# A change to a kernel

A Trainium2 kernel in raw Bass. Each change is traced through the code before it is run; then its result is given, and at the end why.

## The inputs

From the reference program:

~~~python
kernel_name = 'mk_conv_preact_d2_conv_nchw192_r2_4ca40f'
~~~

The reference program's inputs, by name, type and shape:

~~~text
x: float32 [4, 96, 128, 128]
L0_conv_ln_w: float32 [96]
L0_conv_ln_b: float32 [96]
L0_conv_q_w: float32 [96, 96]
L0_conv_q_dw: float32 [96, 1, 3, 3]
L0_conv_kv_w: float32 [48, 96]
L0_conv_kv_dw: float32 [48, 1, 3, 3]
L0_conv_proj_w: float32 [96, 96]
L0_conv_temperature: float32 [8, 1, 1]
L1_conv_w1: float32 [96, 96, 1, 1]
L1_conv_w3: float32 [96, 96, 3, 3]
L1_conv_w5: float32 [96, 96, 5, 5]
L1_conv_wd: float32 [96, 96, 3, 3]
L1_conv_wf: float32 [96, 384, 1, 1]
~~~

## The kernel

This version passes the check below. Parts that the changes do not touch are left out, as marked.

~~~python
from contextlib import ExitStack
import concourse.bass as bass
from concourse import mybir
def build_program(nc, x, ln_w, ln_b, q_w, q_dw, kv_w, kv_dw, proj_w, temperature, w1, w3, w5, wd, wf, out):
    f32, f16, i32 = mybir.dt.float32, mybir.dt.float16, mybir.dt.int32
    ALU = mybir.AluOpType
    ACT = mybir.ActivationFunctionType
    AX = mybir.AxisListType
    B, C, H, W = x.shape
    P = 128
    HEADS, GROUPS = 8, 32
    CG = C // GROUPS
    KV = kv_w.shape[0]
    KC = KV // 2
    HD = C // HEADS
    CO = C + KV
# ... lines 17 to 19 left out
    BANK = 512
    AR = BANK // W
    AT = H // AR
    AD = 4
    NP = CO + C
# ... lines 25 to 28 left out
    GR = 8
    GS = H // GR
    VP = 32
    SR = 8
    SS = H // SR
# ... lines 34 to 36 left out
    XP = 2
    XL = SR * W // BANK
    YSCALE = 64.0
    WTOP = 4096.0
    KIND_TAPS = (2, 3, 3)
    KIND_AT = (0, 2, 5)
    TERMS = (((1, None), (3, None)), ((0, None), (2, 1), (4, 3)), ((0, 1), (2, 3), (4, None)))
    FOLD = [t for kind in TERMS for t in kind]
# ... lines 45 to 58 left out
    TWO_ROWS = [(0, True), (2, True), (4, False), (5, True), (7, False)]
# ... lines 60 to 67 left out
    NLOW = len(TWO_ROWS) + 16
    ctx = ExitStack()
    with ctx:
        def sb(name, shape, dt=f32):
            return ctx.enter_context(nc.sbuf_tensor(name, shape, dt))
        START = 4
        counted = []
        def sem(name):
            counted.append(ctx.enter_context(nc.semaphore(name)))
            return counted[-1]
        def plain_sem(name):
            return ctx.enter_context(nc.semaphore(name))
# ... lines 80 to 88 stand in the diff
        ident = sb("ident", [P, P])
        center = sb("center", [C, C])
        gmean = sb("gmean", [C, C])
        pT = sb("pT", [C, C])
        cbias = sb("cbias", [P, CO])
        stats = sb("stats", [C, AT, 6])
        small = sb("small", [P, 64])
        edge = sb("edge", [C, 4, SS])
        emask = sb("emask", [C, 2, SS])
        vr = sb("vr", [P, AD, AR])
        sd = sb("sd", [P, AD, AR])
# ... lines 100 to 111 stand in the diff
        vs = work[:, 6040:6040 + 2 * GR * VP].rearrange("p (i r c) -> p i r c", i=2, r=GR)
        Qf = Q[:, :, :].rearrange("p c h -> p (c h)")
        halfs = lambda k: Qf[:, k * HALF:(k + 1) * HALF].bitcast(f16)
        hi = [halfs(i) for i in range(2)]
# ... lines 116 to 118 left out
        y2 = Qf[0:C, 7 * HALF:7 * HALF + SI * WP].rearrange("p (r w) -> p r w", w=WP)
        rsum = Qf[0:C, 7 * HALF + SI * WP:7 * HALF + (SI + ROWS[0]) * WP].rearrange("p (r w) -> p r w", w=WP)
        assert 7 * HALF + (SI + ROWS[0]) * WP <= CO * H
        csum = work[0:C, 0:SI * COLS[0]].rearrange("p (r w) -> p r w", w=COLS[0])
        rcsum = work[0:C, SI * COLS[0]:(SI + ROWS[0]) * COLS[0]].rearrange("p (r w) -> p r w", w=COLS[0])
        ob = work[0:C, 1920:1920 + SR * W]
        mid = [work[0:C, 4000 + i * OUTS:4000 + (i + 1) * OUTS] for i in range(3)]
# ... lines 126 to 130 left out
        def plain_views(t):
            grid = y2.rearrange("p (k s) (j c) -> p c s k j", s=2, c=2)
            return [(both(t[0:C], 1 + c), grid[:, c]) for c in range(2)]
        def sum_views(t):
            grid = rsum.rearrange("p k (j c) -> p c k j", c=2)
            return [(part_view(t[0:C], (0, 1 + c)), grid[:, c]) for c in range(2)] + \
                   [(both(t[0:C], 0), csum.rearrange("p (k s) j -> p s k j", s=2)), (part_view(t[0:C], (0, 0)), rcsum)]
        raw5 = Qf[0:C, 0:2400]
        raw3 = Qf[0:C, 2400:2400 + 864]
        rawd = Qf[0:C, 3264:3264 + 864]
# ... lines 141 to 150 stand in the diff
        wT = Qf[0:C, 9000:9000 + CO]
        wTs = Qf[0:C, 9150:9150 + CO]
        lnbb = Qf[0:C, 9300:9300 + P]
        res = Qf[:, 9500:9500 + 3 * 43].rearrange("p (k i) -> p k i", k=3)
        onesr = Qf[0:1, 9700:9700 + P]
# ... lines 156 to 162 stand in the diff
        s_x = pair("rows_loaded")
# ... lines 164 to 169 stand in the diff
        s_y1 = sem("normed_tile")
        s_pa = sem("projected_tile")
        s_sq = sem("squared_tile")
        s_vr = sem("variance_sum")
        s_sd = sem("deviation_of_tile")
        s_rr = sem("rstd_of_tile")
        s_sqrt = sem("square_roots")
        s_pq = sem("scaled_tile")
        s_q = sem("stored_tile")
        s_T = sem("band_matrices")
        s_dw = sem("depthwise_chunk")
        s_qd = sem("stored_chunk")
        s_S = pair("gram_strip")
        s_vs = pair("value_strip")
        s_g = pair("gram_products")
        s_vt = pair("value_transposed")
# ... lines 186 to 192 stand in the diff
        s_h = sem("high_parts")
        s_l = sem("low_parts")
        s_ext = pair("parts_placed")
        EXT = 8 * 16
        NPLACES = 24
        s_cv = sem("convolved_part")
        s_m0 = sem("shared_part_copied")
        s_mid = sem("partial_outputs")
        s_res = sem("residual_added")
        s_out = sem("output_written")
# ... lines 203 to 213 stand in the diff
                self.s, self.base, self.n = s, base, 0
            def done(self, ins):
                ins.then_inc(self.s, 1)
                self.n += 1
            def value(self):
                return self.base + self.n
        @block.sync
        def _(sync):
            loads = [
# ... lines 223 to 230 left out
                (col(TEMP), bass.AP(tensor=temperature.tensor, offset=0, ap=[[1, HEADS], [0, HD], [1, 1]])),
                (rawdw[:, 0:3 * C, :].rearrange("p m d -> p (m d)"),
                 bass.AP(tensor=q_dw.tensor, offset=0, ap=[[0, P], [1, 9 * C]])),
                (rawdw[:, 3 * C:3 * CO, :].rearrange("p m d -> p (m d)"),
                 bass.AP(tensor=kv_dw.tensor, offset=0, ap=[[0, P], [1, 9 * KV]])),
            ]
            for s_ in counted:
                sync.sem_inc(s_, START)
            for dst, src in loads:
                sync.dma_start(dst, src).then_inc(s_w, 16)
            assert len(loads) == NLOADS
            def load_rows(image, m):
                sync.dma_start(X[:, bass.ds(m * SR * W + XP * W, SR * W)] if not isinstance(m, int) else
                               X[:, (m * SR + XP) * W:((m + 1) * SR + XP) * W],
# ... lines 245 to 251 stand in the diff
                    for ct in range(2):
                        q = 2 * row + ct
                        places.append((wp[32 * q:32 * q + 32, k, :], wh[64:C, rt + row, ct, :]))
            for ck in (1, 2):
                for q in range(3):
                    at = len(TWO_ROWS) + 8 * (ck - 1)
                    places.append((wp[32 * q:32 * q + 32, at:at + 8, :], wh[64:C, :, KIND_AT[ck] + q, :]))
            for dst, src in places:
                sync.dma_start(dst, src).then_inc(s_wt, 16)
            assert len(places) == NPLACES
            def place_low(b, m, i):
                sync.wait_ge(s_h, (b * SS + m) * 6 + 6 + START)
                sync.dma_start(hi2[i][0:C, 0:PART_END], hi[i][0:C, 0:PART_END]).then_inc(s_ext[i], 16)
                sync.wait_ge(s_l, (b * SS + m) * 6 + 6 + START)
# ... lines 266 to 269 left out
                for dst, channel, shift, start, end in copies:
                    sync.dma_start(dst[:, start:end], low[channel:channel + 32, start + shift:end + shift]).then_inc(s_ext[i], 16)
            with sync.Fori(0, B) as b:
                place_low(b, 0, 0)
                place_low(b, 1, 1)
                for m in range(SS):
                    i = m % 2
                    with sync.If(b < B - 1):
                        sync.wait_ge(s_res, b * SS + m + 1 + START)
                        sync.wait_ge(s_y2, (b * SS + min(m + 1, SS - 1) + 1) * 3 + START)
                        load_rows(bass.ds((b + 1) % B, 1), m)
                    sync.wait_ge(s_mid, (b * SS + m + 1) * SV + START)
                    sync.dma_start(out[bass.ds(b, 1), :, m * SR:(m + 1) * SR, :].rearrange("o c h w -> (o c) (h w)"),
                                   ob).then_inc(s_out, 16)
                    if m < SS - 2:
                        place_low(b, m + 2, i)
            sync.wait_ge(s_out, B * SS * 16 + START)
        @block.gpsimd
        def _(pool):
            n = [0]
            def link(ins):
                n[0] += 1
                ins.then_inc(s_pool0, 1)
                pool.wait_ge(s_pool0, n[0])
# ... lines 294 to 296 left out
            link(pool.memset(center[:], -1.0 / C))
            link(pool.affine_select(out=center[:], in_=center[:], compare_op=ALU.not_equal, fill=1.0 - 1.0 / C, base=0,
# ... lines 299 to 310 left out
            link(pool.memset(res, 0.0))
            link(pool.affine_select(out=res, in_=res, compare_op=ALU.not_equal, fill=1.0, base=0,
# ... lines 313 to 321 left out
            link(pool.memset(emask[:, 1, SS - 1:SS], 0.0))
            link(pool.memset(onesr, 1.0))
            link(pool.memset(X[:, 0:XP * W], 0.0))
# ... lines 325 to 336 stand in the diff
        @block.tensor
        def _(pe):
            setup = Steps(s_pt)
            mm, tr = nc.tensor.matmul, nc.tensor.transpose
            idc = ident[0:C, 0:C]
            pe.wait_ge(s_w, NLOADS * 16)
            pe.wait_ge(s_pool0, NPOOL)
            setup.done(tr(ps[0:C, 0, 0:C], qw, idc))
            setup.done(tr(ps[0:C, 0, C:CO], kvw, ident[0:KV, 0:KV]))
# ... lines 346 to 356 stand in the diff
                    terms.append((k3[:, :, (dy - 1) * 3 + dx - 1], 1))
                if dy % 2 == 0 and dx % 2 == 0:
                    terms.append((kd[:, :, dy // 2 * 3 + dx // 2], 3))
                if t == TAPS // 2:
                    terms.append((raw1, 0))
                for m, (w, br) in enumerate(terms):
                    last = mm(ps[0:C, (4 + t // 5) % 8, t % 5 * C:(t % 5 + 1) * C], w, wfT[:, br, :],
                              start=m == 0, stop=m == len(terms) - 1)
                if t % 5 == 4:
# ... lines 366 to 374 stand in the diff
                pe.wait_ge(s_st, first + N_VG + START)
                st.done(mm(ps[0:C, 7, 0:1], gmean[:], col(VG), start=True, stop=True))
            with pe.Fori(0, B) as b:
                st = Steps(s_pst, b * NPST)
                group_means(st, b * NST)
                with pe.Fori(0, AT // AD) as t4:
                    for i in range(AD):
                        n = b * AT + t4 * AD + i
                        pe.wait_ge(s_y1, n + 1 + START)
                        pe.wait_ge(s_pq, n + 1 - AD + START)
                        for r in range(AR):
                            last = mm(ps[:, 2 * i + r // 2, r % 2 * 256:r % 2 * 256 + NP], y1[:, i, r * W:(r + 1) * W],
                                      proj[:], start=True, stop=True)
                        last.then_inc(s_pa, 1)
                with pe.Fori(0, DK // 2) as k2:
                    for i in range(2):
                        n = b * DK + k2 * 2 + i
                        pe.wait_ge(s_q, (b + 1) * AT + START)
# ... lines 393 to 401 left out
                def gram(g2, first):
                    for i in range(2):
# ... lines 404 to 408 left out
                        last.then_inc(s_g[i], 1)
# ... lines 410 to 416 left out
                with pe.Fori(1, GS // 2) as g2:
                    gram(g2, False)
                pe.wait_ge(s_st, b * NST + N_SCALED + START)
                st.done(tr(ps[0:QK, 3, 0:QK], att[0:QK, P:P + QK], ident[0:QK, 0:QK]))
                pe.wait_ge(s_st, b * NST + N_ATT + START)
                st.done(mm(ps[:, 3, 0:C], att[0:C, 3 * P:4 * P], pT[:], start=True, stop=True))
                with pe.Fori(0, AT // 2) as t2:
                    for i in range(2):
                        for j in range(2):
                            pe.wait_ge(s_vc[j], (b + 1) * (GS // 2) + START)
                        pe.wait_ge(s_st, b * NST + N_MBLK + START)
                        pe.wait_ge(s_x1[i], b * (AT // 2) + t2 + START)
                        for j in range(AR):
# ... lines 430 to 436 stand in the diff
                        m = b * SS + m2 * 2 + i
                        for q, part in enumerate(TIME):
                            rk, ck = part
# ... lines 440 to 442 left out
                            for r_ in range(KIND_TAPS[rk]):
                                for c_ in range(KIND_TAPS[ck]):
                                    rt, ct = KIND_AT[rk] + r_, KIND_AT[ck] + c_
                                    steps.append((wh[:, rt, ct, :], window(h, r_, c_)))
                                    steps.append((wl[:, rt, ct, :], window(h2, r_, c_)))
# ... lines 448 to 453 stand in the diff
                            elif q == 1:
                                pe.wait_ge(s_mid, m * SV + START)
                            elif q == 8:
                                pe.wait_ge(s_mid, m * SV + 2 + START)
                            for k, (w, src) in enumerate(steps):
                                last = mm(ps[0:C, PSBANK[part], 0:OUTS], w, src, start=k == 0, stop=k == len(steps) - 1)
                            last.then_inc(s_cv, 1)
# ... lines 461 to 466 stand in the diff
            with act.Fori(0, B) as b:
                deviation(b * NPST + 2)
                act.wait_ge(s_st, b * NST + N_AFF + START)
                def normed(t, i):
                    act.wait_ge(s_pa, b * AT + t + 1 - AD + START)
                    act.activation(y1[:, i, :], X[:, bass.ds(t * BANK + XP * W, BANK)], ACT.Identity,
                                   bias=col(SBI), scale=col(SA)).then_inc(s_y1, 1)
                def squares(t, i):
                    act.wait_ge(s_pa, b * AT + t + 1 + START)
                    act.wait_ge(s_vr, b * AT + t - 1 + START)
                    act.activation(sq[:, i % 2], ps[:, 2 * i:2 * i + 2, :].rearrange("p b (r c) -> p (b r) c", r=2)[:, :, CO:NP],
                                   ACT.Square, scale=float(C) ** -0.5).then_inc(s_sq, 1)
                def deviations(t, i):
                    act.wait_ge(s_vr, b * AT + t + 1 + START)
                    act.activation(sd[:, i, :], vr[:, i, :], ACT.Sqrt, bias=epsc[:]).then_inc(s_sd, 1)
                with act.Fori(0, 1) as t4:
# ... lines 483 to 492 left out
                with act.Fori(0, DK // 2) as k2:
                    for i in range(2):
                        act.wait_ge(s_dw, b * DK + k2 * 2 + i + 1 + START)
                        act.activation(Q[:, bass.ds((k2 * 2 + i) * DC, DC), :].rearrange("p (k c) h -> p k (c h)", k=2),
                                       ps[:, 4 + 2 * i:6 + 2 * i, 0:3 * H], ACT.Copy).then_inc(s_qd, 1)
                act.wait_ge(s_qd, (b + 1) * DK + START)
                with act.Fori(0, GS // 2) as g2:
                    n = b * (GS // 2) + g2
                    for i in range(2):
                        act.wait_ge(s_vt[i], n + START)
                        act.activation(vs[:, i, :, 0:KC], Q[:, QK:CO, bass.ds((g2 * 2 + i) * GR, GR)].rearrange("p c r -> p r c"),
                                       ACT.Copy).then_inc(s_vs[i], 1)
                    for i in range(2):
                        act.wait_ge(s_vt[i], n + 1 + START)
                        act.activation(vT[:, bass.ds((g2 * 2 + i) * 2 * P, 2 * P)], ps[:, 1 + i, 0:2 * P], ACT.Copy).then_inc(s_vc[i], 1)
                act.wait_ge(s_st, b * NST + N_DIAG + START)
                act.activation(col(DIAG, QK), col(DIAG, QK), ACT.Sqrt).then_inc(s_sqrt, 1)
# ... lines 510 to 515 stand in the diff
                    n = b * SS + m
                    act.wait_ge(s_sum, n * 2 + START)
                    act.wait_ge(s_l, n * 6 + START)
                    for lo_, hi_, bias, scale in ((0, 2, edge[:, 1, bass.ds(m, 1)], edge[:, 0, bass.ds(m, 1)]),
                                                  (2, SI - 2, col(SBI), col(SA)),
                                                  (SI - 2, SI, edge[:, 3, bass.ds(m, 1)], edge[:, 2, bass.ds(m, 1)])):
                        act.activation(y2[:, lo_:hi_, 2:2 + W],
                                       X[:, bass.ds(m * SR * W + lo_ * W, (hi_ - lo_) * W)].rearrange("p (r w) -> p r w", w=W),
                                       ACT.Identity, bias=bias, scale=scale).then_inc(s_y2, 1)
# ... lines 525 to 527 left out
                    for dst, src in plain_views(hi[i]):
                        act.activation(dst, src, ACT.Copy).then_inc(s_h, 1)
                    act.wait_ge(s_sum, n * 2 + 2 + START)
                    for dst, src in sum_views(hi[i]):
                        act.activation(dst, src, ACT.Copy).then_inc(s_h, 1)
                def shared(m, q, dst):
                    act.wait_ge(s_cv, (b * SS + m) * 9 + q + 1 + START)
                    act.wait_ge(s_mid, (b * SS + m) * SV + START)
                    act.activation(dst, ps[0:C, PSBANK[TIME[q]], 0:OUTS], ACT.Copy, scale=col(OSC)).then_inc(s_m0, 1)
                prepare(0, 0, False)
                prepare(1, 1, False)
                with act.Fori(0, SS // 2 - 1) as m2:
                    for i in range(2):
                        shared(m2 * 2 + i, 0, mid[0])
                        prepare(m2 * 2 + 2 + i, i, True)
                for i in range(2):
                    shared(SS - 2 + i, 0, mid[0])
        @block.vector
        def _(dve):
            v = nc.vector
            setup = Steps(s_dv)
            def link(steps, ins):
                steps.done(ins)
                dve.wait_ge(steps.s, steps.value())
            dve.wait_ge(s_w, NLOADS * 16)
# ... lines 553 to 608 stand in the diff
                link(st, v.bn_aggr(small[0:C, MEAN:MEAN + 2], stats[:].rearrange("p t s -> p (t s)")))
                dve.wait_ge(s_pst, pst + 1 + START)
                link(st, v.tensor_copy(col(MG), ps[0:C, 7, 0:1]))
                link(st, v.tensor_tensor(col(DEV), col(MEAN), col(MG), ALU.subtract))
                link(st, v.scalar_tensor_tensor(col(VG), col(DEV), col(DEV), col(VAR), ALU.mult, ALU.add))
                dve.wait_ge(s_sqrt, root + START)
# ... lines 615 to 631 stand in the diff
                def scaled(t, i):
                    n = b * AT + t
                    dve.wait_ge(s_sd, n + 1 + START)
                    v.reciprocal(rr[:, i, :], sd[:, i, :]).then_inc(s_rr, 1)
                    dve.wait_ge(s_rr, n + 1 + START)
                    dve.wait_ge(s_q, n - 1 + START)
                    v.tensor_tensor(pq[:, i % 2], ps[:, 2 * i:2 * i + 2, :].rearrange("p b (r c) -> p (b r) c", r=2)[:, :, 0:CO],
                                    rr[:, i, :].unsqueeze(2).broadcast_to([P, AR, CO]), ALU.mult).then_inc(s_pq, 1)
                variances(0, 0)
                with dve.Fori(0, AT // AD - 1) as t4:
# ... lines 642 to 644 left out
                for i in range(AD):
                    if i < AD - 1:
                        variances(AT - AD + i + 1, i + 1)
                    scaled(AT - AD + i, i)
                with dve.Fori(0, DK // 2) as k2:
                    for i in range(2):
                        dve.wait_ge(s_dw, b * DK + k2 * 2 + i - 1 + START)
                        dve.wait_ge(s_out, b * SS * 16 + START)
                        taps = V[:, :, bass.ds((k2 * 2 + i) * DM, DM)].rearrange("p j m -> p m j").unsqueeze(2)
                        mask = band[:].rearrange("p (i j) -> p i j", j=3).unsqueeze(1)
                        v.tensor_tensor(T[:, i].rearrange("p m (i j) -> p m i j", j=3),
                                        taps.broadcast_to([P, DM, BW // 3, 3]), mask.broadcast_to([P, DM, BW // 3, 3]),
                                        ALU.mult).then_inc(s_T, 1)
                dve.wait_ge(s_qd, (b + 1) * DK + START)
                v.memset(vs[:, :, :, KC:VP], 0.0)
                with dve.Fori(0, GS // 2) as g2:
# ... lines 661 to 670 stand in the diff
                link(st, v.tensor_scalar(col(DIAG, QK), col(DIAG, QK), 1e-24, None, ALU.max))
                dve.wait_ge(s_sqrt, b * 3 + 2 + START)
                link(st, v.reciprocal(col(RN, QK), col(DIAG, QK)))
                link(st, v.tensor_scalar(att[0:QK, P:P + QK], att[0:QK, 0:QK], col(RN, QK), None, ALU.mult))
                dve.wait_ge(s_pst, b * NPST + 3 + START)
                logits = att[0:C, 2 * P:2 * P + KC]
                link(st, v.tensor_scalar(logits, ps[0:C, 3, C:QK], col(RN), col(TEMP), ALU.mult, ALU.mult))
                link(st, v.tensor_tensor(logits, logits, amask[:], ALU.add))
                link(st, v.tensor_reduce(col(NMX), logits, AX.X, ALU.max, negate=True))
                dve.wait_ge(s_exp, b + 1 + START)
                link(st, v.reciprocal(col(RDEN), col(DEN)))
                link(st, v.tensor_scalar(att[0:C, 3 * P:4 * P].rearrange("p (j c) -> p j c", j=4)[:, :, 0:KC],
                                         att[0:C, 2 * P + 32:2 * P + 32 + KC].unsqueeze(1).broadcast_to([C, 4, KC]),
                                         col(RDEN), None, ALU.mult))
                dve.wait_ge(s_pst, b * NPST + 4 + START)
                for j in range(AR):
                    st.done(v.tensor_copy(mblk[VP * j:VP * (j + 1), j, :], ps[VP * j:VP * (j + 1), 3, 0:C]))
                with dve.Fori(0, AT // 2) as t2:
                    n = b * (AT // 2) + t2
                    for i in range(2):
# ... lines 691 to 701 stand in the diff
                for k in range(4):
                    st.done(v.tensor_scalar(edge[:, k, :], emask[:, k // 2, :], col(SA if k % 2 == 0 else SBI), None, ALU.mult))
                assert st.n == NST, st.n
                def sums(m):
                    n = b * SS + m
                    dve.wait_ge(s_y2, n * 3 + 3 + START)
                    dve.wait_ge(s_h, n * 6 + START)
                    v.tensor_tensor(rsum, y2[:, 1:SI - 1:2, :], y2[:, 2:SI:2, :], ALU.add).then_inc(s_rs, 1)
                    v.tensor_tensor(csum, y2[:, :, 1:WP - 1:2], y2[:, :, 2:WP:2], ALU.add).then_inc(s_sum, 1)
                    dve.wait_ge(s_rs, n + 1 + START)
                    v.tensor_tensor(rcsum, rsum[:, :, 1:WP - 1:2], rsum[:, :, 2:WP:2], ALU.add).then_inc(s_sum, 1)
                def lows(m, i, m2):
                    n = b * SS + m
                    dve.wait_ge(s_ext[1 - i], (b * (SS // 2) + m2) * EXT + START)
                    dve.wait_ge(s_sum, n * 2 + 2 + START)
                    views = zip(plain_views(low) + sum_views(low), plain_views(hi[i]) + sum_views(hi[i]))
                    for k, ((dst, src), (high, _)) in enumerate(views):
                        dve.wait_ge(s_h, n * 6 + k + 1 + START)
                        v.tensor_tensor(dst, src, high, ALU.subtract).then_inc(s_l, 1)
                def partial(m):
# ... lines 722 to 725 left out
                    for c in range(2):
                        dve.wait_ge(s_cv, n * 9 + 2 + c + START)
                        v.scalar_tensor_tensor(mid[1 + c], bank(1 + c), col(OSC), mid[0], ALU.mult, ALU.add).then_inc(s_mid, 1)
                    dve.wait_ge(s_mid, n * SV + 2 + START)
                    dve.wait_ge(s_out, n * 16 + START)
                    for s_ in range(2):
                        dve.wait_ge(s_cv, n * 9 + 4 + s_ + START)
                        for c in range(2):
                            v.scalar_tensor_tensor(quarter[:, s_, c], bank(3 + s_).rearrange("p (k j) -> p k j", j=HC), col(OSC),
                                                   mid[1 + c].rearrange("p (k j) -> p k j", j=HC),
                                                   ALU.mult, ALU.add).then_inc(s_mid, 1)
                def final(m):
                    n = b * SS + m
                    quarter = ob.rearrange("p (k s j c) -> p s c k j", s=2, j=HC, c=2)
                    dve.wait_ge(s_res, n + 1 + START)
                    for s_ in range(2):
                        for c in range(2):
                            q = 5 + 2 * s_ + c
                            dve.wait_ge(s_cv, n * 9 + q + 1 + START)
                            v.scalar_tensor_tensor(quarter[:, s_, c], ps[0:C, PSBANK[TIME[q]], 0:OUTS].rearrange("p (k j) -> p k j", j=HC),
                                                   col(OSC), quarter[:, s_, c], ALU.mult, ALU.add).then_inc(s_mid, 1)
                def next_statistics(m, i, count):
                    with dve.If(b < B - 1):
                        dve.wait_ge(s_x[i], ((b + 1) * (SS // 2) + count) * 16 + START)
                        statistics(m)
                def unit_pair(m2, first):
                    for i in range(2):
                        m = m2 * 2 + i
                        partial(m)
                        sums(m + 2)
                        if not (first and i == 0):
                            next_statistics(m - 1, 1 - i, m2 + i)
                        final(m)
                        lows(m + 2, i, m2 + 1 + i)
# ... lines 760 to 764 left out
                with dve.Fori(1, SS // 2 - 1) as m2:
                    unit_pair(m2, False)
                for i in range(2):
                    m = SS - 2 + i
# ... lines 769 to 790 left out
~~~

## The check

Each version is built for the chip and then run in the instruction-level simulator with its race detector on. The run must end, and the outputs must be finite and agree with the reference within bounds. A version can fail by a data race, a semaphore race, a deadlock, NaN or inf, wrong values, a read of memory that it has not written, or a refusal by the build. The simulator fills memory that was never written with NaN and refuses most reads of bytes that still belong to an earlier tile. The race detector takes semaphore waits and drains, with what follows from them, as order. Queue order serves between TensorE's matmuls and transposes, except in the row-tile case below; on another engine it does not order a compute instruction's write after an earlier compute instruction's read, whatever the distance. It also counts as data races, when nothing orders them, two engines on one PSUM bank and 32-partition quadrant, reads included; two matmuls from different row tiles of one tiling mode into one bank and quadrant; and two Pool instructions in which different Q7 cores both read or both write the same 16 partitions, the cores being counted from each operand's start partition. A wait on an engine's compute instruction covers its earlier compute instructions. Most reads of SBUF or PSUM bytes last written under another tensor's name are refused, padding included.

## Change 1, to the kernel above

~~~diff
--- before.py
+++ after.py
@@ -80,9 +80,14 @@
         X = sb("X", [C, (H + 2 * XP) * W])
         Q = sb("Q", [P, CO, H])
         work = sb("work", [P, 6592])
-        wh = sb("wh", [P, 8, 8, C], f16)
-        wl = sb("wl", [P, 8, 8, C], f16)
-        wp = sb("wp", [P, NLOW, C], f16)
+        W16 = sb("W16", [P, (2 * 64 + NLOW) * C], f16)
+        taps16 = lambda k: W16[:, k * 64 * C:(k + 1) * 64 * C].rearrange("p (r x c) -> p r x c", r=8, x=8)
+        wh = taps16(0)
+        wl = taps16(1)
+        wp = W16[:, 2 * 64 * C:].rearrange("p (n c) -> p n c", c=C)
+        W32 = W16[0:C].bitcast(f32)
+        FOLDED_AT = (2 * 64 + NLOW) * C // 2 - 5 * 5 * C
+        folded = W32[:, FOLDED_AT:].rearrange("p (y n) -> p y n", y=5)
         proj = sb("proj", [C, NP])
         V = sb("V", [P, 3, 3 * CO])
         band = sb("band", [P, BW])
@@ -100,12 +105,14 @@
         rr = sb("rr", [P, AD, AR])
         epsc = sb("epsc", [P, 1])
         amask = sb("amask", [C, KC])
+        tsums = sb("tsums", [C, 4, AT // 2])
         ps = ctx.enter_context(nc.psum_tensor("ps", [P, 8, BANK], f32))
         sq = work[:, 0:2 * AR * C].rearrange("p (i r c) -> p i r c", i=2, r=AR)
         pq = work[:, 768:768 + 2 * AR * CO].rearrange("p (i r c) -> p i r c", i=2, r=AR)
         y1 = work[0:C, 4000:4000 + AD * BANK].rearrange("p (i n) -> p i n", i=AD)
         att = work[:, 0:4 * P]
         mblk = work[:, 4 * P:4 * P + 4 * C].rearrange("p (j c) -> p j c", j=4)
+        junk = [work[0:C, a:a + BANK] for a in (900, 900 + BANK)]
         T = work[:, 1940:1940 + 2 * DM * BW].rearrange("p (i m x) -> p i m x", i=2, m=DM)
         vT = work[:, 1940:1940 + AT * P]
         S = work[:, 0:2 * GR * QK].rearrange("p (i r c) -> p i r c", i=2, r=GR)
@@ -141,10 +148,10 @@
         raw1 = Qf[0:C, 4128:4128 + 96]
         rawf = Qf[0:C, 4224:4224 + 384]
         wfT = Qf[0:C, 4608:4608 + 384].rearrange("p (b c) -> p b c", b=4)
-        folded = Qf[0:C, 4992:4992 + 2400]
         rawdw = Qf[:, 7392:7392 + 9 * CO].rearrange("p (m d) -> p m d", d=3)
-        rfold = Qf[0:C, 9900:9900 + 8 * 5 * C].rearrange("p (r x c) -> p r x c", r=8, x=5)
-        fast = Qf[0:C, 0:64 * C].rearrange("p (r x c) -> p r x c", r=8, x=8)
+        turned = Qf[:, 5000:5000 + 3 * CO]
+        rdiff = work[0:C, 0:4 * 5 * C].rearrange("p (k x c) -> p k x c", k=4, x=5)
+        fastrow = [W32[:, a:a + 8 * C].rearrange("p (x c) -> p x c", x=8) for a in (3 * 4 * C, 64 * C)]
         qw = Qf[0:C, 8700:8700 + 96]
         kvw = Qf[0:KV, 8796:8796 + 96]
         pw = Qf[0:C, 8892:8892 + 96]
@@ -156,7 +163,7 @@
         def col(i, n=C):
             return small[0:n, i:i + 1]
         LNW, LNB, TEMP, MEAN, VAR, MG, DEV, VG, RSTD, SA, SBI, AMAX, POW, WSC, OSC, DIAG, RN, NMX, DEN, RDEN, RES0 = range(21)
-        RT, GMAX = 24, 25
+        GMAX, FMAX = 25, 26
         def pair(name):
             return [sem(name + "0"), sem(name + "1")]
         s_w = plain_sem("weights_loaded")
@@ -164,6 +171,10 @@
         s_pool0 = plain_sem("constants_made")
         s_pt = plain_sem("setup_products")
         s_dv = plain_sem("setup_vector_steps")
+        s_fold = plain_sem("setup_scalar_steps")
+        s_fmax = plain_sem("largest_folded_weights")
+        s_V = plain_sem("depthwise_taps_turned")
+        s_split = plain_sem("weight_split_steps")
         s_st = sem("image_vector_steps")
         s_pst = sem("image_products")
         s_exp = sem("softmax_exponentials")
@@ -186,7 +197,8 @@
         s_vc = pair("value_copied")
         s_o = pair("attention_tile")
         s_x1 = pair("x1_tile")
-        s_bn = sem("x1_statistics")
+        s_bn = sem("tile_statistics")
+        s_xs = sem("x1_tile_sums")
         s_y2 = sem("normed_rows")
         s_rs = sem("row_sums")
         s_sum = sem("all_sums")
@@ -203,11 +215,15 @@
         SV = 10
         s_wt = plain_sem("weights_placed")
         NLOADS = 13
-        N_AMAX, N_SPLIT = 30, 40
+        N_RES, N_AMAX, N_GMAX, N_WSC = 7, 8, 10, 14
+        N_COPIES = 4
+        N_TURNED = 3 * (3 + 2)
+        N_SPLIT = 4 + 8 * (8 + 2) + 1
         NPOOL = 22
         N_MEAN, N_VG, N_AFF = 1, 4, 7
         N_DIAG, N_SCALED, N_NMX, N_ATT, N_MBLK = (N_AFF + k for k in (4, 6, 9, 11, 15))
-        NST, NPST = N_MBLK + N_AFF + 4, 6
+        N_TILES = N_MBLK + 5
+        NST, NPST = N_TILES + N_AFF + 4, 6
         block = ctx.enter_context(nc.Block())
         class Steps:
             def __init__(self, s, base=0):
@@ -245,7 +261,7 @@
                                x[image, :, m * SR:(m + 1) * SR, :].rearrange("o c h w -> (o c) (h w)")).then_inc(s_x[m % 2], 16)
             for m in range(SS):
                 load_rows(slice(0, 1), m)
-            sync.wait_ge(s_dv, N_SPLIT)
+            sync.wait_ge(s_split, N_SPLIT)
             places = [(wh[C:P], wh[0:32]), (wl[C:P], wh[32:64])]
             for k, (rt, second) in enumerate(TWO_ROWS):
                 for row in range(1 + second):
@@ -325,12 +341,56 @@
             link(pool.memset(X[:, (XP + H) * W:], 0.0))
             link(pool.memset(epsc[:], EPS))
             assert n[0] == NPOOL
+            pool.wait_ge(s_w, NLOADS * 16)
+            pool.wait_ge(s_dv, N_RES)
+            turning = Steps(s_V)
+            for j in range(3):
+                for d in range(3):
+                    at = RES0 + (d + j - 1) % 3
+                    turn = small[:, at:at + 1]
+                    product = turned if d else V[:, j, :]
+                    turning.done(pool.tensor_scalar(product, rawdw[:, :, d], turn, None, ALU.mult))
+                    pool.wait_ge(s_V, turning.value())
+                    if d:
+                        turning.done(pool.tensor_tensor(V[:, j, :], V[:, j, :], turned, ALU.add))
+                        pool.wait_ge(s_V, turning.value())
+            assert turning.n == N_TURNED
+            def split_weights():
+                split = Steps(s_split)
+                def step(ins):
+                    split.done(ins)
+                    pool.wait_ge(s_split, split.value())
+                pool.wait_ge(s_fold, N_COPIES + 5)
+                rows = {}
+                for t, (plus, minus) in enumerate(FOLD):
+                    if minus is None:
+                        rows[t] = folded[:, plus].rearrange("p (x c) -> p x c", x=5)
+                for k, t in enumerate(t for t in range(8) if t not in rows):
+                    plus, minus = FOLD[t]
+                    rows[t] = rdiff[:, k]
+                    step(pool.tensor_tensor(rdiff[:, k].rearrange("p x c -> p (x c)"), folded[:, plus], folded[:, minus],
+                                            ALU.subtract))
+                plain = [t for t in range(8) if FOLD[t][1] is None]
+                for k, t in enumerate(plain + [t for t in range(8) if t not in plain]):
+                    fast = fastrow[k // 4]
+                    for ct, (plus, minus) in enumerate(FOLD):
+                        if minus is None:
+                            step(pool.tensor_copy(fast[:, ct], rows[t][:, plus]))
+                        else:
+                            step(pool.tensor_tensor(fast[:, ct], rows[t][:, plus], rows[t][:, minus], ALU.subtract))
+                    step(pool.tensor_copy(wh[0:C, t], fast))
+                    step(pool.tensor_tensor(wl[0:C, t], fast, wh[0:C, t], ALU.subtract))
+                step(pool.memset(wp.rearrange("p n c -> p (n c)"), 0.0))
+                assert split.n == N_SPLIT
             with pool.Fori(0, B) as b:
                 with pool.Fori(0, AT // 2) as t2:
                     for i in range(2):
                         pool.wait_ge(s_pq, b * AT + t2 * 2 + i + 1 + START)
                         pool.tensor_tensor(Q[:, :, bass.ds((t2 * 2 + i) * AR, AR)].rearrange("p c r -> p r c"), pq[:, i],
                                            cbias[:].unsqueeze(1).broadcast_to([P, AR, CO]), ALU.add).then_inc(s_q, 1)
+                with pool.If(b < 1):
+                    pool.wait_ge(s_q, AT + START)
+                    split_weights()
                 with pool.Fori(0, SS) as m:
                     pool.wait_ge(s_mid, (b * SS + m) * SV + 6 + START)
                     pool.tensor_tensor(ob, ob, X[:, bass.ds(m * SR * W + XP * W, SR * W)], ALU.add).then_inc(s_res, 1)
@@ -346,11 +406,13 @@
             setup.done(tr(ps[0:C, 0, CO:NP], pw, idc))
             for k in range(4):
                 setup.done(tr(ps[0:C, 1, k * C:(k + 1) * C], rawf[:, k * C:(k + 1) * C], idc))
-            pe.wait_ge(s_dv, 5)
+            pe.wait_ge(s_dv, 4)
             setup.done(mm(ps[0:C, 2, 0:CO], center[:], wTs, start=True, stop=True))
             setup.done(mm(ps[:, 3, 0:CO], lnbb, wT, start=True, stop=True))
             k3, k5, kd = (a.rearrange("m (c t) -> m c t", c=C) for a in (raw3, raw5, rawd))
             for t in range(TAPS):
+                if t == 20:
+                    pe.wait_ge(s_fold, 1)
                 dy, dx = divmod(t, 5)
                 terms = [(k5[:, :, t], 2)]
                 if 1 <= dy <= 3 and 1 <= dx <= 3:
@@ -366,9 +428,9 @@
                     setup.done(last)
             pe.wait_ge(s_dv, N_AMAX)
             setup.done(tr(ps[0:1, 1, 0:C], col(AMAX), idc))
-            pe.wait_ge(s_dv, N_AMAX + 2)
+            pe.wait_ge(s_dv, N_GMAX)
+            pe.wait_ge(s_fold, N_COPIES)
             setup.done(mm(ps[0:C, 2, 0:1], onesr[0:1, 0:C], small[0:1, GMAX:GMAX + 1], start=True, stop=True))
-            pe.wait_ge(s_wt, NPLACES * 16)
             def group_means(st, first):
                 pe.wait_ge(s_st, first + N_MEAN + START)
                 st.done(mm(ps[0:C, 7, 0:1], gmean[:], col(MEAN), start=True, stop=True))
@@ -430,7 +492,7 @@
                             last = mm(ps[0:C, 5 + i, j * W:(j + 1) * W], mblk[:, j, :],
                                       vT[:, bass.ds((t2 * 2 + i) * P, P)], start=True, stop=True)
                         last.then_inc(s_o[i], 1)
-                group_means(st, b * NST + N_MBLK)
+                group_means(st, b * NST + N_TILES)
                 assert st.n == NPST
                 with pe.Fori(0, SS // 2) as m2:
                     for i in range(2):
@@ -448,6 +510,7 @@
                             for rt, ct, rows, k in LOWS[part]:
                                 steps.append((wp[0:rows, k, :], window(l[0:rows], rt - KIND_AT[rk], ct - KIND_AT[ck])))
                             if q == 0:
+                                pe.wait_ge(s_wt, NPLACES * 16)
                                 pe.wait_ge(s_h, m * 6 + 6 + START)
                                 pe.wait_ge(s_ext[i], (b * (SS // 2) + m2 + 1) * EXT + START)
                                 pe.wait_ge(s_m0, m + START)
@@ -461,6 +524,16 @@
         @block.scalar
         def _(act):
             act.wait_ge(s_pool0, NPOOL)
+            act.wait_ge(s_pt, 7)
+            act.wait_ge(s_dv, 1)
+            act.activation(pT[:], ps[0:C, 0, CO:NP], ACT.Copy).then_inc(s_fold, 1)
+            act.activation(proj[:, CO:NP], center[:], ACT.Copy).then_inc(s_fold, 1)
+            act.wait_ge(s_pt, 9)
+            act.activation(proj[:, 0:CO], ps[0:C, 2, 0:CO], ACT.Copy).then_inc(s_fold, 1)
+            act.activation(cbias[:], ps[:, 3, 0:CO], ACT.Copy).then_inc(s_fold, 1)
+            act.wait_ge(s_dv, N_WSC)
+            for k in range(5):
+                act.activation(folded[:, k], ps[0:C, (4 + k) % 8, 0:5 * C], ACT.Copy, scale=col(WSC)).then_inc(s_fold, 1)
             def deviation(products):
                 act.wait_ge(s_pst, products + START)
                 act.activation(col(RSTD), ps[0:C, 7, 0:1], ACT.Sqrt, bias=epsc[0:C]).then_inc(s_sqrt, 1)
@@ -510,6 +583,13 @@
                 act.wait_ge(s_st, b * NST + N_NMX + START)
                 act.activation(att[0:C, 2 * P + 32:2 * P + 32 + KC], att[0:C, 2 * P:2 * P + KC], ACT.Exp, bias=col(NMX),
                                accum_out=col(DEN)).then_inc(s_exp, 1)
+                with act.Fori(0, AT // 2) as t2:
+                    act.wait_ge(s_x1[0], b * (AT // 2) + t2 + 1 + START)
+                    xt = X[:, bass.ds(t2 * 2 * BANK + XP * W, BANK)]
+                    act.activation(junk[0], xt, ACT.Copy, scale=1.0 / BANK,
+                                   accum_out=tsums[:, 0, bass.ds(t2, 1)]).then_inc(s_xs, 1)
+                    act.activation(junk[1], xt, ACT.Square, bias=col(MEAN), scale=-1.0,
+                                   accum_out=tsums[:, 1, bass.ds(t2, 1)]).then_inc(s_xs, 1)
                 deviation(b * NPST + 6)
                 act.wait_ge(s_st, (b + 1) * NST + START)
                 def prepare(m, i, gate):
@@ -553,56 +633,39 @@
             dve.wait_ge(s_pool0, NPOOL)
             dve.wait_ge(s_pt, 7)
             link(setup, v.tensor_copy(wT, ps[0:C, 0, 0:CO]))
-            link(setup, v.tensor_copy(pT[:], ps[0:C, 0, CO:NP]))
             link(setup, v.tensor_copy(wfT.rearrange("p b c -> p (b c)"), ps[0:C, 1, 0:4 * C]))
             link(setup, v.tensor_scalar(wTs, wT, col(LNW), None, ALU.mult))
             link(setup, v.tensor_scalar(lnbb, ident[0:C, :], 0.0, col(LNB), ALU.mult, ALU.add))
-            dve.wait_ge(s_pt, 9)
-            link(setup, v.tensor_copy(proj[:, 0:CO], ps[0:C, 2, 0:CO]))
-            link(setup, v.tensor_copy(proj[:, CO:NP], center[:]))
-            link(setup, v.tensor_copy(cbias[:], ps[:, 3, 0:CO]))
+            for k in range(3):
+                link(setup, v.tensor_reduce(small[:, RES0 + k:RES0 + k + 1], res[:, k, :], AX.X, ALU.add))
+            assert setup.n == N_RES
+            def statistics(m):
+                for k in range(XL):
+                    v.bn_stats(stats[:, bass.ds(m * XL + k, 1), :].rearrange("p o s -> p (o s)"),
+                               X[:, bass.ds((m * XL + k) * BANK + XP * W, BANK)]).then_inc(s_bn, 1)
+            with dve.Fori(0, SS // 2) as m2:
+                for i in range(2):
+                    dve.wait_ge(s_x[i], m2 * 16 + 16 + START)
+                    statistics(m2 * 2 + i)
+            dve.wait_ge(s_pt, 14)
             for k in range(5):
-                dve.wait_ge(s_pt, 10 + k)
-                link(setup, v.tensor_copy(folded[:, k * 5 * C:(k + 1) * 5 * C], ps[0:C, (4 + k) % 8, 0:5 * C]))
-            grid = folded.rearrange("p (y x c) -> p y (x c)", y=5, x=5)
-            for t, (plus, minus) in enumerate(FOLD):
-                dst = rfold[:, t].rearrange("p x c -> p (x c)")
-                if minus is None:
-                    link(setup, v.tensor_copy(dst, grid[:, plus]))
-                else:
-                    link(setup, v.tensor_tensor(dst, grid[:, plus], grid[:, minus], ALU.subtract))
-            for t, (plus, minus) in enumerate(FOLD):
-                if minus is None:
-                    link(setup, v.tensor_copy(fast[:, :, t], rfold[:, :, plus]))
-                else:
-                    link(setup, v.tensor_tensor(fast[:, :, t], rfold[:, :, plus], rfold[:, :, minus], ALU.subtract))
-            fastf = fast.rearrange("p r x c -> p (r x c)")
-            link(setup, v.tensor_reduce(col(AMAX), fastf, AX.X, ALU.max, apply_absolute_value=True))
+                v.tensor_reduce(small[0:C, FMAX + k:FMAX + k + 1], ps[0:C, (4 + k) % 8, 0:5 * C], AX.X, ALU.max,
+                                apply_absolute_value=True).then_inc(s_fmax, 1)
+            dve.wait_ge(s_fmax, 5)
+            link(setup, v.tensor_reduce(col(AMAX), small[0:C, FMAX:FMAX + 5], AX.X, ALU.max))
             assert setup.n == N_AMAX
             dve.wait_ge(s_pt, 15)
             link(setup, v.tensor_reduce(small[0:1, GMAX:GMAX + 1], ps[0:1, 1, 0:C], AX.X, ALU.max))
             link(setup, v.tensor_scalar(small[0:1, GMAX:GMAX + 1], small[0:1, GMAX:GMAX + 1], 1e-30, None, ALU.max))
+            assert setup.n == N_GMAX
             dve.wait_ge(s_pt, 16)
             link(setup, v.tensor_copy(col(AMAX), ps[0:C, 2, 0:1]))
             link(setup, v.tensor_scalar(col(POW).bitcast(i32), col(AMAX).bitcast(i32), 0x7F800000, None, ALU.bitwise_and))
             link(setup, v.reciprocal(col(WSC), col(POW)))
             link(setup, v.tensor_scalar(col(WSC), col(WSC), WTOP, None, ALU.mult))
+            assert setup.n == N_WSC
             link(setup, v.tensor_scalar(col(OSC), col(POW), 1.0 / (WTOP * YSCALE), None, ALU.mult))
-            whf, wlf = (a[0:C].rearrange("p r x c -> p (r x c)") for a in (wh, wl))
-            link(setup, v.memset(wp[:].rearrange("p n c -> p (n c)"), 0.0))
-            link(setup, v.tensor_scalar(whf, fastf, col(WSC), None, ALU.mult))
-            link(setup, v.scalar_tensor_tensor(wlf, fastf, col(WSC), whf, ALU.mult, ALU.subtract))
-            assert setup.n == N_SPLIT
-            for k in range(3):
-                link(setup, v.tensor_reduce(small[:, RES0 + k:RES0 + k + 1], res[:, k, :], AX.X, ALU.add))
-            for j in range(3):
-                for d in range(3):
-                    r = RES0 + (d + j - 1) % 3
-                    if d == 0:
-                        link(setup, v.tensor_scalar(V[:, j, :], rawdw[:, :, d], small[:, r:r + 1], None, ALU.mult))
-                    else:
-                        link(setup, v.scalar_tensor_tensor(V[:, j, :], rawdw[:, :, d], small[:, r:r + 1], V[:, j, :],
-                                                           ALU.mult, ALU.add))
+            dve.wait_ge(s_V, N_TURNED)
             def affine(st, pst, root, tiles, scale):
                 dve.wait_ge(s_bn, tiles + START)
                 v.memset(col(MG), 0.0)
@@ -615,17 +678,9 @@
                 link(st, v.reciprocal(col(RSTD), col(RSTD)))
                 link(st, v.tensor_scalar(col(SA), col(RSTD), scale, None, ALU.mult))
                 st.done(v.scalar_tensor_tensor(col(SBI), col(MG), -1.0, col(SA), ALU.mult, ALU.mult))
-            def statistics(m):
-                for k in range(XL):
-                    v.bn_stats(stats[:, bass.ds(m * XL + k, 1), :].rearrange("p o s -> p (o s)"),
-                               X[:, bass.ds((m * XL + k) * BANK + XP * W, BANK)]).then_inc(s_bn, 1)
-            for i in range(2):
-                dve.wait_ge(s_x[i], SS // 2 * 16 + START)
-            with dve.Fori(0, SS) as m:
-                statistics(m)
             with dve.Fori(0, B) as b:
                 st = Steps(s_st, b * NST + START)
-                affine(st, b * NPST, b * 3 + 1, b * 2 * AT + AT, 1.0)
+                affine(st, b * NPST, b * 3 + 1, b * 3 * AT // 2 + AT, 1.0)
                 def variances(t, i):
                     dve.wait_ge(s_sq, b * AT + t + 1 + START)
                     v.tensor_reduce(vr[:, i, :], sq[:, i % 2], AX.X, ALU.add).then_inc(s_vr, 1)
@@ -661,10 +716,10 @@
                     for i in range(2):
                         dve.wait_ge(s_g[i], b * (GS // 2) + g2 + START)
                         v.tensor_copy(S[:, i], Q[:, 0:QK, bass.ds((g2 * 2 + i) * GR, GR)].rearrange("p c r -> p r c")).then_inc(s_S[i], 1)
-                for i in range(2):
-                    dve.wait_ge(s_g[i], (b + 1) * (GS // 2) + START)
+                dve.wait_ge(s_g[0], (b + 1) * (GS // 2) + START)
                 v.memset(att[:, 3 * P:4 * P], 0.0)
                 v.memset(mblk, 0.0)
+                dve.wait_ge(s_g[1], (b + 1) * (GS // 2) + START)
                 link(st, v.tensor_copy(att[0:QK, 0:QK], ps[0:QK, 0, 0:QK]))
                 link(st, v.tensor_tensor(att[0:QK, P:P + QK], att[0:QK, 0:QK], ident[0:QK, 0:QK], ALU.mult))
                 link(st, v.tensor_reduce(col(DIAG, QK), att[0:QK, P:P + QK], AX.X, ALU.add))
@@ -691,11 +746,18 @@
                         xt = X[:, bass.ds((t2 * 2 + i) * BANK + XP * W, BANK)]
                         dve.wait_ge(s_o[i], n + 1 + START)
                         v.tensor_tensor(xt, ps[0:C, 5 + i, :], xt, ALU.add).then_inc(s_x1[i], 1)
-                    for i in range(2):
-                        xt = X[:, bass.ds((t2 * 2 + i) * BANK + XP * W, BANK)]
-                        dve.wait_ge(s_x1[i], n + 1 + START)
-                        v.bn_stats(stats[:, bass.ds(t2 * 2 + i, 1), :].rearrange("p o s -> p (o s)"), xt).then_inc(s_bn, 1)
-                affine(st, b * NPST + 4, b * 3 + 3, (b + 1) * 2 * AT, YSCALE)
+                    dve.wait_ge(s_x1[1], n + 1 + START)
+                    v.bn_stats(stats[:, bass.ds(t2 * 2 + 1, 1), :].rearrange("p o s -> p (o s)"), xt).then_inc(s_bn, 1)
+                even = stats[:].rearrange("p (t s) (h f) -> p s f t h", s=2, h=2)[:, 0]
+                twice = lambda a: a.unsqueeze(2).broadcast_to([C, AT // 2, 2])
+                dve.wait_ge(s_xs, (b + 1) * AT + START)
+                v.memset(col(MG), 0.0)
+                link(st, v.tensor_copy(even[:, 1], twice(tsums[:, 0])))
+                link(st, v.tensor_scalar(tsums[:, 2], tsums[:, 0], col(MEAN), None, ALU.subtract))
+                link(st, v.scalar_tensor_tensor(tsums[:, 3], tsums[:, 2], -float(BANK), tsums[:, 2], ALU.mult, ALU.mult))
+                link(st, v.tensor_tensor(tsums[:, 3], tsums[:, 3], tsums[:, 1], ALU.add))
+                link(st, v.tensor_scalar(even[:, 2], twice(tsums[:, 3]), 0.5, None, ALU.mult))
+                affine(st, b * NPST + 4, b * 3 + 3, (b + 1) * 3 * AT // 2, YSCALE)
                 v.memset(y2[:, :, 0:2], 0.0)
                 v.memset(y2[:, :, 2 + W:WP], 0.0)
                 dve.wait_ge(s_st, st.value())
~~~

### Trace

1. The diff, in order.
   - `wh`, `wl`, `wp` become views of one tensor `W16`. `folded` becomes an fp32 view of its tail.
   - New `tsums`, `junk`, `turned`, `rdiff` (`work[0:C, 0:4*5*C]`) and `fastrow`.
   - New semaphores `s_fold`, `s_fmax`, `s_V`, `s_split`, `s_xs`, and new step constants.
   - sync: the weight placement waits on `s_split`.
   - Pool: builds `V`, and splits the weights inside image 0.
   - PE: `t == 20` waits `s_fold` 1. The last setup product waits `s_fold` 4. `pe.wait_ge(s_wt, NPLACES * 16)` moves to the convolution's `q == 0`.
   - ACT: four setup copies, five scaled copies of `folded`, and sums of the even x1 tiles.
   - DVE: statistics come earlier, maxima are read from PSUM, and tile sums are merged into `stats`.

2. Sizes. The printed lines imply C=96 (`wh[C:P]` takes 32 partitions) and NLOW = 5+16 = 21. `W16` has 149*96 = 14304 f16, as many bytes as the three old tensors. `tsums` adds 4*(AT//2)*4 bytes, 256 with AT=32. The growth is small, and no space problem follows.

3. Do the views in `W16` overwrite live data? In fp32 columns `wh` is 0:3072, `wl` 3072:6144, `wp` 6144:7152, and FOLDED_AT = 7152-2400 = 4752. `fastrow[0]` is 1152:1920, which is `wh` rows 3 and 4. `fastrow[1]` is 6144:6912, inside `wp` and over folded rows 2 to 4. The order is t = 0, 1, 2, 7 with `fastrow[0]`, then 3, 4, 5, 6 with `fastrow[1]`. The first four write `wl` rows 0, 1, 2, 7; row 7 is 5760:6144, over folded row 2. Folded rows 0 to 4 were already consumed for the differences in `rdiff`, and the plain rows 1, 3, 0, 4 are each read before they are overwritten. The last four read only `rdiff`, and `wp` is cleared at the end. The aliasing is sound in Pool order, each step being waited on.

4. Counts. Split steps are 4 + 8*10 + 1 = 85 = N_SPLIT. Turning is 3*(1+2+2) = 15 = N_TURNED. DVE setup: wT, wfT, wTs, lnbb are 4, three residues make 7, AMAX 8, GMAX 10, then copy, POW, WSC, WSC are 14. `s_fold` gets 4 copies and 5 folded rows. These agree.

5. Scale. AMAX is now the maximum of the folded taps, not of their differences. A scaled tap lies below 2*4096, and two differences multiply by at most 4, giving under 32768. That fits fp16, and OSC uses the same POW, so values are consistent.

6. Setup PSUM banks up to the maxima. ACT reads bank 0 for `pT` after `s_dv` 1, so after DVE's read of that bank. PE overwrites bank 0 at t=20 only after `s_fold` 1. The copies from banks 2 and 3 precede `s_fold` 4, which PE awaits before rewriting bank 2. DVE reads banks 4, 5, 6, 7, 0 for maxima before N_WSC, and ACT reads them after. This part closes.

7. Who protects banks 4 to 7 and 0 until ACT has finished the scaled copies? ACT runs `act.wait_ge(s_dv, N_WSC)` and then `act.activation(folded[:, k], ps[0:C, (4 + k) % 8, 0:5 * C], ...)`. For k=3 this reads bank 7, partitions 0 to 95, columns 0 to 479, and raises `s_fold` to 8. PE's next write into bank 7 is `mm(ps[0:C, 7, 0:1], gmean[:], col(MEAN), ...)` in `group_means(st, 0)`. Its wait is `s_st >= N_MEAN + START`.

8. Does that wait carry the ACT copy? `s_st` is raised by DVE's `bn_aggr`. Before it DVE does the OSC step, `dve.wait_ge(s_V, N_TURNED)`, `dve.wait_ge(s_bn, tiles + START)` and the memset of MG. `s_V` comes from Pool, which waited on `s_w` and `s_dv` 7. `s_bn` is DVE's own. DVE's other waits are `s_w`, `s_pool0`, `s_pt`, `s_x`, `s_fmax` and its own `s_dv`. None follows an ACT folded copy. PE's own knowledge of ACT stops at `s_fold >= N_COPIES`, which is 4, while the bank 7 read is increment 8. The removed `s_wt` wait formerly held PE until the weights were placed, hence until `folded` had been read. It now stands only in the convolution, far later.

9. By time, for image 0: after N_WSC, ACT has copies of banks 4, 5 and 6 to do before bank 7, each 480 elements, while DVE has one small op, a memset and a `bn_aggr`. PE's product can reach bank 7 before or during the copy. The Trainium skill's PSUM page states that a TensorE write and a ScalarE read on one bank and quadrant collide, with no arbitration. The check counts exactly this, and column 0 is also common to both. A data race stands. Bank 0 (k=4) is safe: PE's projection waits on `s_y1`, which ACT raises after its copies.

10. Is `rdiff` private while Pool splits? Pool enters `split_weights()` after `s_q >= AT + START` and uses `work[0:96, 0:1920]`. DVE's `S` is `work[:, 0:2 * GR * QK]`, also from column 0. DVE writes it after `s_qd >= DK + START` and `s_g` at its start value. `s_qd` follows PE's depthwise products, which of Pool's counts wait only for `s_q` AT, raised before the split begins. No DVE wait names `s_split`. So the `S` copies of image 0 and Pool's `rdiff` reads and writes share bytes with no order, a second race.

11. Remaining places. `V` is awaited through `s_V`. `y2`, `edge` and the second `affine` keep their waits. In the tile sums, ACT waits `s_x1[0]` and raises `s_xs` twice per trip, AT per image, which DVE awaits as `(b + 1) * AT`. `s_bn` gains AT/2 per image after AT, matching 3*AT/2. No earlier fault appears there.

12. Weighing. The bank 7 pair is unordered on every schedule and comes first, in setup of image 0. The `rdiff` against `S` pair follows in the same image. No cycle of waits or build refusal was found ahead of them. The forecast is a data race, first at PSUM bank 7 between ACT's copy of `folded[:, 3]` and PE's group mean.

Verdict before the run: it fails with a data race (chance of passing: 4 in 100).

### Result

The version failed with a semaphore race.

~~~text
SemaphoreRace: DVE (I-4402) waits for semaphore $101 rows_loaded0 >= 20, which can be met by SP (I-110) (incremented it to 20) and also by SP (I-124) (incremented it to 132): on hardware the wait may pass after either.
~~~

## Trying a fix

The message names `s_x[0]`. SP issues all sixteen `load_rows` without a wait, eight per semaphore, so the increments run from START = 4 to 20 and finally 132. The change made DVE wait for `m2 * 16 + 16 + START`, which is 20 on the first trip. Later loads are ordered neither after that wait nor after the first load, so engine completions of several DMAs can fill the count. The old wait for `SS // 2 * 16 + START`, 132, counted all of them. The repair needs both full counts before the early statistics loop; more semaphores would be a larger alternative. Steps 7 to 10 found two further unordered pairs. PE also needs `s_fold` at `N_COPIES + 5` before bank 7 is reused, and DVE needs `s_split` complete before `S` reuses the bytes of `rdiff`.

~~~diff
--- before.py
+++ after.py
@@ -432,4 +432,5 @@
             pe.wait_ge(s_fold, N_COPIES)
             setup.done(mm(ps[0:C, 2, 0:1], onesr[0:1, 0:C], small[0:1, GMAX:GMAX + 1], start=True, stop=True))
+            pe.wait_ge(s_fold, N_COPIES + 5)
             def group_means(st, first):
                 pe.wait_ge(s_st, first + N_MEAN + START)
@@ -644,8 +645,8 @@
                     v.bn_stats(stats[:, bass.ds(m * XL + k, 1), :].rearrange("p o s -> p (o s)"),
                                X[:, bass.ds((m * XL + k) * BANK + XP * W, BANK)]).then_inc(s_bn, 1)
-            with dve.Fori(0, SS // 2) as m2:
-                for i in range(2):
-                    dve.wait_ge(s_x[i], m2 * 16 + 16 + START)
-                    statistics(m2 * 2 + i)
+            for i in range(2):
+                dve.wait_ge(s_x[i], SS // 2 * 16 + START)
+            with dve.Fori(0, SS) as m:
+                statistics(m)
             dve.wait_ge(s_pt, 14)
             for k in range(5):
@@ -712,4 +713,5 @@
                                         ALU.mult).then_inc(s_T, 1)
                 dve.wait_ge(s_qd, (b + 1) * DK + START)
+                dve.wait_ge(s_split, N_SPLIT)
                 v.memset(vs[:, :, :, KC:VP], 0.0)
                 with dve.Fori(0, GS // 2) as g2:
~~~

The full counts leave no load that can stand in for another. The `s_fold` wait follows the product that ACT's scaled copies need, and Pool's split needs only `s_fold` and `s_q`, so neither added wait closes a cycle. Both semaphores are raised once only, to 9 and 85, so the waits hold in every image. Remaining risks are the merged tile statistics, the repeated writes to `junk` and the fp32 views of `W16`, none of which has yet run to the end. Chance of passing: 77 in 100.

The patched version failed with a data race.

~~~text
RaceCondition: Single-core race (core 0)
WRITE(work) without proper synchronization with prior op WRITE(work) which is Activation instruction #165, but this WRITE is only synchronized with Activation instructions through #164.
Prior Instruction I-2542 : ACT Activation out=[dt.float32@work_set+900:[[6592, 96], [1, 512]], dt.float32@tsums_set:R[Activation_tmp_2540][[64, 96], [1, 1]]] in=[dt.float32@X_set:R[Activation_tmp_2536][[16896, 96], [1, 512]], 0, 0.001953125, 0] func=ActivationFunctionType.Copy  update:S[x1_tile_sums]++1
Current Instruction I-2542 : ACT Activation out=[dt.float32@work_set+900:[[6592, 96], [1, 512]], dt.float32@tsums_set:R[Activation_tmp_2540][[64, 96], [1, 1]]] in=[dt.float32@X_set:R[Activation_tmp_2536][[16896, 96], [1, 512]], 0, 0.001953125, 0] func=ActivationFunctionType.Copy  update:S[x1_tile_sums]++1
~~~

### A second try, on top of the first

The first try's fault is gone: the run passes the `s_x` waits and meets another fault that the first one hid. Both operations in the message are the same ACT line, the Copy into `work` from column 900, which is `junk[0]`, raising `x1_tile_sums`. The change's new loop writes `junk[0]` and `junk[1]` on every trip and waits only for `s_x1[0]`. Nothing then orders a trip's write after ACT's own write of the trip before, as the message says: #165 is the prior write, and ACT is known only through #164. The Square into `junk[1]` has the same slip. Each trip raises `s_xs` twice, so at trip `t2` of image `b` the earlier trips have raised it to `b * AT + t2 * 2 + START`. A wait for that count at the top of the trip covers both buffers.

~~~diff
--- before.py
+++ after.py
@@ -587,4 +587,5 @@
                 with act.Fori(0, AT // 2) as t2:
                     act.wait_ge(s_x1[0], b * (AT // 2) + t2 + 1 + START)
+                    act.wait_ge(s_xs, b * AT + t2 * 2 + START)
                     xt = X[:, bass.ds(t2 * 2 * BANK + XP * W, BANK)]
                     act.activation(junk[0], xt, ACT.Copy, scale=1.0 / BANK,
~~~

With `AT // 2` trips the count grows by `AT` per image, so the new wait asks only for increments that ACT has already issued and cannot deadlock; the first trip of image 0 asks for `START`. Both `junk` buffers are then ordered between trips. The last columns of `junk[1]` touch `ob`, but existing waits separate those uses. What remains untested is the merge of tile sums into `stats` and the later convolution, whose counts agree on paper. Chance of passing: 80 in 100.

The patched version passed the check.

The run confirms that the waits, with the added one on `s_xs`, satisfy the check; the patched version was not run on a chip. The first fault is cured by counting all loads, which gives up overlapping the first statistics with later loads. The `s_xs` wait is real order between trips, though nothing printed reads `junk`; as far as the printed lines show, it only satisfies the check and guards no result on a chip. The `s_fold` and `s_split` waits were never tested alone, so neither is proven necessary by a run. The first try says that bank 7 needs `s_fold` at `N_COPIES + 5`; its read is the increment to `N_COPIES + 4`, and the last one is the read of bank 0, which the wait on `s_y1` already covers.

## Why change 1 failed

The Trainium skill's DMA page gives the rule: where DMAs in flight share a semaphore, a later one's early engine completions can fill a partial count; the removed wait asked for the full total. A chip would be harmed: a load may run on up to 16 engines, each adding 1, so `bn_stats` could read rows not yet landed. The second rule is the race detector's: a repeated ACT write needs a wait or a drain that orders it after the earlier one, even into scratch.

The trace in hindsight. No step examined the moved statistics loop. Step 1 says only "statistics come earlier", and step 8 lists `s_x` among DVE's waits without asking which increments meet it. The unspaced loads, `s_x[m % 2]` and the new partial count, set beside the removed wait, showed the fault before the run.

Step 11 counted the `s_xs` increments of the tile sums but did not ask what orders one trip's writes into `junk` after the last trip's.

Step 12's ranking is false: the `s_x` wait stands before the setup maxima, so it is met ahead of bank 7.

No run reported the two races of steps 7 to 10, but the printed waits support both. The patched version has neither: it waits `pe.wait_ge(s_fold, N_COPIES + 5)` before the group means and `dve.wait_ge(s_split, N_SPLIT)` before the `S` copies.

To carry over. When a change replaces a wait for the full total of several DMAs in flight on one semaphore by waits for partial counts, check whether increments of the later DMAs can meet each partial count.
